# Start-up block: when the Activation queue begins zeroing the edge-row buffer, relative to the constant and weight loads

A Trainium2 kernel in raw Bass, reviewed for correctness before it was run.

## The reference

~~~python
import numpy as np
import jax
import jax.numpy as jnp
def _softmax(x, axis=-1):
    return jax.nn.softmax(x, axis=axis)
def _gelu(x):
    return jax.nn.gelu(x, approximate=True)
def _silu(x):
    return jax.nn.silu(x)
def _sigmoid(x):
    return jax.nn.sigmoid(x)
def _layernorm(x, axis=-1, eps=1e-05):
    m = jnp.mean(x, axis=axis, keepdims=True)
    v = jnp.var(x, axis=axis, keepdims=True)
    return (x - m) / jnp.sqrt(v + eps)
def _scatter_add(tgt, idx, src, axis=0):
    return tgt.at[idx].add(src)
def _segment_sum(src, seg, n):
    return jax.ops.segment_sum(src, seg, n)
kernel_name = 'mk_gnn_resnorm_d4_gnn_r8_a0bdeb'
def setup_inputs(seed: int=0):
    np.random.seed(seed)
    _w = jnp.asarray
    def _rec_inputs():
        import jax
        import jax.numpy as jnp
        _gk = jax.random.key(seed)
        x = -0.000202 + 1 * jax.random.normal(jax.random.fold_in(_gk, 1), (12500, 64), jnp.float32)
        src = jax.random.randint(jax.random.fold_in(_gk, 2), (400000,), 0, 12500, jnp.int32)
        dst = jax.random.randint(jax.random.fold_in(_gk, 3), (400000,), 0, 12500, jnp.int32)
        _o = jnp.argsort(dst, stable=True)
        src = src[_o]
        dst = dst[_o]
        edge_attr_64 = jax.random.uniform(jax.random.fold_in(_gk, 12), (400000, 64), jnp.float32, 0.0, 1)
        edge_weight = jax.random.uniform(jax.random.fold_in(_gk, 14), (400000,), jnp.float32, 0.0, 0.999998)
        return (x, src, dst, edge_attr_64, edge_weight)
    x, src, dst, edge_attr_64, edge_weight = _rec_inputs()
    def _L0_gnn_setup():
        import jax, jax.numpy as jnp
        import numpy as np
        N_NODES = 12500
        N_EDGES = 200000
        N_IN = 64
        N_OUT = 64
        key = jax.random.key(seed)
        k_x, k_w, k_src, k_dst, k_val = jax.random.split(key, 5)
        X = jax.random.normal(k_x, (N_NODES, N_IN), dtype=jnp.float32)
        limit = float(np.sqrt(6.0 / (N_IN + N_OUT)))
        W = jax.random.uniform(k_w, (N_IN, N_OUT), dtype=jnp.float32, minval=-limit, maxval=limit)
        edge_src = jax.random.randint(k_src, (N_EDGES,), 0, N_NODES, dtype=jnp.int32)
        edge_dst = jax.random.randint(k_dst, (N_EDGES,), 0, N_NODES, dtype=jnp.int32)
        edge_val = jax.random.uniform(k_val, (N_EDGES,), dtype=jnp.float32)
        return {'X': X, 'W': W, 'edge_val': edge_val, 'edge_src': edge_src, 'edge_dst': edge_dst}
    _L0_gnn_all = _L0_gnn_setup()
    _L0_gnn_in = {k: v for k, v in _L0_gnn_all.items() if k in ('W',)}
    del _L0_gnn_all
    def _L1_gnn_setup():
        import jax, jax.numpy as jnp
        import numpy as np
        N, E, D, K = (12500, 156250, 64, 64)
        key = jax.random.key(seed)
        ks = jax.random.split(key, 12)
        s = 1.0 / np.sqrt(D)
        return {'x': jax.random.normal(ks[0], (N, D), dtype=jnp.float32), 'i': jax.random.randint(ks[1], (E,), 0, N), 'j': jax.random.randint(ks[2], (E,), 0, N), 'rbf': jax.random.uniform(ks[3], (E, K), dtype=jnp.float32), 'Wf1': jax.random.uniform(ks[4], (D, K), jnp.float32, -s, s), 'bf1': jax.random.uniform(ks[5], (D,), jnp.float32, -s, s), 'Wf2': jax.random.uniform(ks[6], (D, D), jnp.float32, -s, s), 'bf2': jax.random.uniform(ks[7], (D,), jnp.float32, -s, s), 'Wl': jax.random.uniform(ks[8], (D, D), jnp.float32, -s, s), 'bl': jax.random.uniform(ks[9], (D,), jnp.float32, -s, s), 'gamma': jnp.ones((D,), jnp.float32), 'beta': jnp.zeros((D,), jnp.float32)}
    _L1_gnn_all = _L1_gnn_setup()
    _L1_gnn_in = {k: v for k, v in _L1_gnn_all.items() if k in ('Wf1', 'bf1', 'Wf2', 'bf2', 'Wl', 'bl', 'gamma', 'beta')}
    del _L1_gnn_all
    def _L2_gnn_setup():
        import jax, jax.numpy as jnp
        import numpy as np
        N_NODES = 12500
        N_EDGES = 125000
        D_IN = 64
        D_OUT = 64
        key = jax.random.key(seed)
        k1, k2, k3, k4, k5 = jax.random.split(key, 5)
        x = jax.random.normal(k1, (N_NODES, D_IN), dtype=jnp.float32)
        edge_index = jax.random.randint(k2, (2, N_EDGES), 0, N_NODES, dtype=jnp.int64)
        bound1 = float(np.sqrt(6.0 / D_IN)) * np.sqrt(2.0)
        bound2 = float(np.sqrt(6.0 / D_OUT)) * np.sqrt(2.0)
        W1 = jax.random.uniform(k3, (D_IN, D_OUT), minval=-bound1, maxval=bound1, dtype=jnp.float32)
        b1 = jnp.zeros((D_OUT,), dtype=jnp.float32)
        W2 = jax.random.uniform(k4, (D_OUT, D_OUT), minval=-bound2, maxval=bound2, dtype=jnp.float32)
        b2 = jnp.zeros((D_OUT,), dtype=jnp.float32)
        return {'x': x, 'edge_index': edge_index, 'W1': W1, 'b1': b1, 'W2': W2, 'b2': b2}
    _L2_gnn_all = _L2_gnn_setup()
    _L2_gnn_in = {k: v for k, v in _L2_gnn_all.items() if k in ('W1', 'b1', 'W2', 'b2')}
    del _L2_gnn_all
    def _L3_gnn_setup():
        import jax, jax.numpy as jnp
        import numpy as np
        N = 6250
        E = 100000
        DIN = 64
        DOUT = 64
        key = jax.random.key(seed)
        k1, k2, k3 = jax.random.split(key, 3)
        x = jax.random.normal(k1, (N, DIN), dtype=jnp.float32)
        edge_index = jax.random.randint(k2, (2, E), 0, N, dtype=jnp.int32)
        limit = float(np.sqrt(6.0 / (DIN + DOUT)))
        weight = jax.random.uniform(k3, (DIN, DOUT), dtype=jnp.float32, minval=-limit, maxval=limit)
        bias = jnp.zeros((DOUT,), dtype=jnp.float32)
        return {'x': x, 'edge_index': edge_index, 'weight': weight, 'bias': bias}
    _L3_gnn_all = _L3_gnn_setup()
    _L3_gnn_in = {k: v for k, v in _L3_gnn_all.items() if k in ('weight', 'bias')}
    del _L3_gnn_all
    return {'x': x, 'src': src, 'dst': dst, 'edge_attr_64': edge_attr_64, 'edge_weight': edge_weight, 'L0_gnn_W': _L0_gnn_in['W'], 'L1_gnn_Wf1': _L1_gnn_in['Wf1'], 'L1_gnn_bf1': _L1_gnn_in['bf1'], 'L1_gnn_Wf2': _L1_gnn_in['Wf2'], 'L1_gnn_bf2': _L1_gnn_in['bf2'], 'L1_gnn_Wl': _L1_gnn_in['Wl'], 'L1_gnn_bl': _L1_gnn_in['bl'], 'L1_gnn_gamma': _L1_gnn_in['gamma'], 'L1_gnn_beta': _L1_gnn_in['beta'], 'L2_gnn_W1': _L2_gnn_in['W1'], 'L2_gnn_b1': _L2_gnn_in['b1'], 'L2_gnn_W2': _L2_gnn_in['W2'], 'L2_gnn_b2': _L2_gnn_in['b2'], 'L3_gnn_weight': _L3_gnn_in['weight'], 'L3_gnn_bias': _L3_gnn_in['bias']}
def reference(x, src, dst, edge_attr_64, edge_weight, L0_gnn_W, L1_gnn_Wf1, L1_gnn_bf1, L1_gnn_Wf2, L1_gnn_bf2, L1_gnn_Wl, L1_gnn_bl, L1_gnn_gamma, L1_gnn_beta, L2_gnn_W1, L2_gnn_b1, L2_gnn_W2, L2_gnn_b2, L3_gnn_weight, L3_gnn_bias):
    import jax
    import jax.numpy as jnp
    def _L0_gnn_ref(X, W, edge_val, edge_src, edge_dst):
        import jax, jax.numpy as jnp
        import numpy as np
        N_NODES = 12500
        N_EDGES = 200000
        N_IN = 64
        N_OUT = 64
        h = X @ W
        msgs = h[edge_src] * edge_val[:, None]
        agg = jax.ops.segment_sum(msgs, edge_dst, num_segments=N_NODES)
        return jax.nn.relu(agg)
    def _L1_gnn_ref(x, i, j, rbf, Wf1, bf1, Wf2, bf2, Wl, bl, gamma, beta):
        import jax, jax.numpy as jnp
        import numpy as np
        N, E, D, K = (12500, 156250, 64, 64)
        Wxh = x @ Wl.T + bl
        h = jax.nn.silu(rbf @ Wf1.T + bf1)
        f_ij = h @ Wf2.T + bf2
        msg = f_ij * Wxh[j]
        agg = jax.ops.segment_sum(msg, i, num_segments=x.shape[0])
        y = x + agg
        mu = jnp.mean(y, axis=-1, keepdims=True)
        var = jnp.var(y, axis=-1, keepdims=True)
        return (y - mu) * jax.lax.rsqrt(var + 1e-05) * gamma + beta
    def _L2_gnn_ref(x, edge_index, W1, b1, W2, b2):
        import jax, jax.numpy as jnp
        import numpy as np
        N_NODES = 12500
        N_EDGES = 125000
        D_IN = 64
        D_OUT = 64
        src = edge_index[0]
        dst = edge_index[1]
        msgs = x[src]
        agg = jax.ops.segment_sum(msgs, dst, num_segments=N_NODES)
        h = x + agg
        h = jax.nn.relu(h @ W1 + b1)
        return h @ W2 + b2
    def _L3_gnn_ref(x, edge_index, weight, bias):
        import jax, jax.numpy as jnp
        import numpy as np
        N = 6250
        E = 100000
        DIN = 64
        DOUT = 64
        n = x.shape[0]
        row, col = (edge_index[0], edge_index[1])
        deg = jax.ops.segment_sum(jnp.ones_like(row, dtype=x.dtype), row, num_segments=n)
        dinv = jnp.where(deg > 0, jax.lax.rsqrt(deg), jnp.zeros_like(deg))
        xw = x @ weight
        msgs = (dinv[row] * dinv[col])[:, None] * xw[col]
        agg = jax.ops.segment_sum(msgs, row, num_segments=n)
        return agg + bias
    edge_index = jnp.stack([src, dst])
    x = _layernorm(x + _L0_gnn_ref(x, L0_gnn_W, edge_weight, src, dst), axis=-1)
    x = _layernorm(x + _L1_gnn_ref(x, src, dst, edge_attr_64, L1_gnn_Wf1, L1_gnn_bf1, L1_gnn_Wf2, L1_gnn_bf2, L1_gnn_Wl, L1_gnn_bl, L1_gnn_gamma, L1_gnn_beta), axis=-1)
    x = _layernorm(x + _L2_gnn_ref(x, edge_index, L2_gnn_W1, L2_gnn_b1, L2_gnn_W2, L2_gnn_b2), axis=-1)
    x = _layernorm(x + _L3_gnn_ref(x, edge_index, L3_gnn_weight, L3_gnn_bias), axis=-1)
    return x
_drawn_inputs = setup_inputs
def setup_inputs(seed=0):
    import zlib
    import numpy as np
    out = dict(_drawn_inputs(seed))
    spreads = {'L1_gnn_gamma': (1.0, 0.2),
     'L1_gnn_beta': (0.0, 0.1),
     'L2_gnn_b1': (0.0, 0.8),
     'L2_gnn_b2': (0.0, 0.8),
     'L3_gnn_bias': (0.0, 0.1)}
    factors = {}
    for name, (base, spread) in spreads.items():
        noise = np.random.default_rng([zlib.crc32(name.encode()), seed]).standard_normal(out[name].shape)
        drawn = base * np.exp(spread * noise) if base else spread * noise
        out[name] = jnp.asarray(drawn.astype(out[name].dtype))
    for name, factor in factors.items():
        out[name] = (out[name] * factor).astype(out[name].dtype)
    return out
~~~

## The kernel before

This version passed the check below.

Parts that the change does not touch are left out, as marked.

~~~python
import numpy as np
import concourse.bass as bass
from concourse import mybir
from contextlib import ExitStack, nullcontext
F32 = mybir.dt.float32
I32 = mybir.dt.int32
ALU = mybir.AluOpType
ACT = mybir.ActivationFunctionType
AX = mybir.AxisListType
NODES, EDGES, D = 12500, 400000, 64
P = 128
TILES = EDGES // P
GROUP = 25
TURNS = TILES // GROUP
CHUNK = 5
CHUNKS = GROUP // CHUNK
TABLES = CHUNK
AHEAD = 10
HALVES = ((0, 10), (10, 25))
NT = 100
ROWS = P * NT
PROWS = ROWS + P
ZR = -(-(PROWS // P) // CHUNK)
SHIFT = 7
BF16 = mybir.dt.bfloat16
PARTS = 3
CREDIT = 5
NCH = 20
WIN = 256
NW = -(-NODES // WIN)
NS = -(-NODES // P)
CELLS = NW * NS
LEAD = 4
FILLED = NW - 3 + LEAD + 1
SLOTS = FILLED * NS
RW = D + 4
HALF = NS // 2
CG = 7
GW = NS // CG
GH = GW // 2
QUARTER = NS * RW // 4
MAGIC = 1.5 * 2.0 ** 30
BC = 13
BT = BC * CHUNK
EPS = 1e-5
class Counter:
    def __init__(self, sem):
        self.sem, self.base = sem, 0
    def at(self, n):
        return n + self.base
def build(nc, a, out):
    ctx = ExitStack()
    with ctx:
        def sb(name, shape, dt=F32):
            return ctx.enter_context(nc.sbuf_tensor(name, shape, dt))
        def counter(name):
            return Counter(ctx.enter_context(nc.semaphore(name)))
        table = [nc.dram_tensor(f"node_table_{n}", (ROWS, D), F32, kind="Internal").ap() for n in range(4)]
        width = [D, D + 1, D, D]
        part = [[nc.dram_tensor(f"partial_{n}_{k}", (PROWS, width[n]), F32, kind="Internal").ap()
                 for k in range(TABLES)] for n in range(4)]
        row_d, rowf_d = ([nc.dram_tensor(f"{what}_{x}", (P, TILES), dt, kind="Internal").ap() for x in ("src", "dst")]
                         for what, dt in (("row", I32), ("rowf", F32)))
        hl_d = [nc.dram_tensor(f"partition_column_{x}", (2, EDGES), BF16, kind="Internal").ap() for x in ("src", "dst")]
        rowbuf = nc.dram_tensor("edge_rows", (P * SLOTS, RW), F32, kind="Internal").ap()
        rows_d = rowbuf.rearrange("(q c) d -> q (c d)", q=P)
        ew_d = nc.dram_tensor("edge_weight_of_cell", (P, CELLS), F32, kind="Internal").ap()
        srcpair_d, dstpair_d = (nc.dram_tensor(f"edge_{x}_pairs", (P, CELLS * 2), BF16, kind="Internal").ap()
                                for x in ("src", "dst"))
        rowx_d = [nc.dram_tensor(f"edge_row_{x}", (1, CELLS * P), BF16, kind="Internal").ap() for x in ("src", "dst")]
        ident = sb("ident", [P, P])
        upper = sb("upper", [P, P])
        identb = sb("identb", [P, P], BF16)
        iota2 = sb("iota2", [P, 2])
        iotab = sb("iotab", [P, WIN], BF16)
        upper_index = sb("upper_index", [P, 1])
        iotas = sb("iotas", [P, NS], BF16)
        zerob = sb("zerob", [P, 2 * (PARTS * D + 1)], BF16)
        negb = sb("negb", [P, P], BF16)
        trib = sb("trib", [P, P], BF16)
        ones = sb("ones", [P, P])
        onesb = sb("onesb", [P, P], BF16)
        strides = sb("strides", [2, P], BF16)
        w0d, wld, wf1d, wf2d, w1d, w2d, w3d = (sb(f"{x}d", [P, P]) for x in ("w0", "wl", "wf1", "wf2", "w1", "w2", "w3"))
        bf1d, b1d = sb("bf1d", [P, 1]), sb("b1d", [P, 1])
        SUMMED = ("bf2", "bl", "b2")
        bias_r = sb("bias_rest", [1, 1 + PARTS, len(SUMMED), D])
        bias_p = sb("bias_parts", [1, PARTS, len(SUMMED), D], BF16)
        bias_b = sb("bias_b", [PARTS, len(SUMMED), D], BF16)
        bf2b, blb, b2b = (bias_b[:, i, :] for i in range(len(SUMMED)))
        flag = sb("flag", [1, 2], I32)
        trash = sb("trash", [P, 1])
        zeros = sb("zeros", [P, QUARTER])
        gamma = sb("gamma", [P, D])
        beta = sb("beta", [P, D])
        bias3 = sb("bias3", [P, D])
        xr = sb("x_rows", [P, NT * D])
        tab3 = sb("tab3", [P, NT, PARTS, D], BF16)
        acc = sb("acc", [P, NT, D + 1])
        dinv = sb("dinv", [P, NT])
        psum = ctx.enter_context(nc.psum_tensor("ps", [P, 8 * 512], F32))
        psb = [psum[:, n * 512:(n + 1) * 512] for n in range(8)]
        settled = ctx.enter_context(nc.semaphore("settled"))
        s_const = counter("s_const")
        s_load = counter("s_load")
        s_zero = counter("s_zero")
        s_diag = counter("s_diag")
        s_clear = counter("s_clear")
        def settle(eng):
            eng.sem_inc(settled, 1)
        loads = [(bias_r[:, 0, i, :], a[name]) for i, name in enumerate(SUMMED)] + [
            (gamma[:, :], a["gamma"].to_broadcast([P, D])), (beta[:, :], a["beta"].to_broadcast([P, D])),
            (bias3[:, :], a["bias3"].to_broadcast([P, D])),
            (xr[:, :], a["x"])]
        weights = ((w0d, "L0_gnn_W"), (wld, "WlT"), (wf1d, "Wf1T"), (wf2d, "Wf2T"), (w1d, "L2_gnn_W1"),
                   (w2d, "L2_gnn_W2"), (w3d, "L3_gnn_weight"))
        blocks = [(w[u * D:(u + 1) * D, u * D:(u + 1) * D], a[name]) for w, name in weights for u in range(2)] + [
            (w[u * D:(u + 1) * D, :], a[name]) for w, name in ((bf1d, "bf1"), (b1d, "b1")) for u in range(2)]
        def clear_quarter(act, w, q):
            act.dma_start(rows_d[:, bass.ds(w * (NS * RW) + q * QUARTER, QUARTER)], zeros[:, :]).then_inc(s_clear.sem, 16)
        with nc.Block() as block:
            @block.sync
            def _(sp):
                for dst, src in loads:
                    sp.dma_start(dst, src).then_inc(s_load.sem, 16)
                sp.wait_ge(s_zero.sem, len(weights))
                for dst, src in blocks:
                    sp.dma_start(dst, src).then_inc(s_diag.sem, 16)
                sp.wait_ge(s_zero.sem, len(weights) + 2 * PARTS)
                for m in range(PARTS):
                    sp.dma_start(bias_b[m:m + 1, :, :], bias_p[:, m, :, :]).then_inc(s_diag.sem, 16)
                sp.wait_ge(s_load.sem, 16 * len(loads))
                sp.wait_ge(s_diag.sem, 16 * (len(blocks) + PARTS))
            @block.scalar
            def _(act):
                act.wait_ge(s_const.sem, 12)
                for w in range(LEAD):
                    for q in range(4):
                        clear_quarter(act, w, q)
            @block.gpsimd
            def _(pool):
                pool.memset(ident[:, :], 0.0).then_inc(s_const.sem, 1)
                pool.memset(upper[:, :], 1.0).then_inc(s_const.sem, 1)
                pool.memset(zeros[:, :], 0.0).then_inc(s_const.sem, 1)
                pool.memset(ones[:, :], 1.0).then_inc(s_const.sem, 1)
                pool.memset(onesb[:, :], 1.0).then_inc(s_const.sem, 1)
                pool.iota(iota2[:, :], pattern=[[P, 2]], base=1, channel_multiplier=1,
                          allow_small_or_imprecise_dtypes=True).then_inc(s_const.sem, 1)
                pool.iota(iotab[:, :], pattern=[[1, WIN]], base=1, channel_multiplier=0,
                          allow_small_or_imprecise_dtypes=True).then_inc(s_const.sem, 1)
                pool.iota(trash[:, :], pattern=[[0, 1]], base=ROWS, channel_multiplier=1,
                          allow_small_or_imprecise_dtypes=True).then_inc(s_const.sem, 1)
                pool.memset(strides[:, :], 1.0).then_inc(s_const.sem, 1)
                pool.memset(zerob[:, :], 0.0).then_inc(s_const.sem, 1)
                pool.iota(iotas[:, :], pattern=[[1, NS]], base=0, channel_multiplier=0,
                          allow_small_or_imprecise_dtypes=True).then_inc(s_const.sem, 1)
                pool.iota(upper_index[:, :], pattern=[[0, 1]], base=-(P + 1), channel_multiplier=-1,
                          allow_small_or_imprecise_dtypes=True).then_inc(s_const.sem, 1)
                pool.wait_ge(s_const.sem, 12)
                pool.memset(strides[0:1, :], float(NT)).then_inc(s_const.sem, 1)
                pool.affine_select(out=ident[:, :], in_=ident[:, :], compare_op=ALU.not_equal, fill=1.0,
                                   base=0, pattern=[[-1, P]], channel_multiplier=1).then_inc(s_const.sem, 1)
                pool.affine_select(out=upper[:, :], in_=upper[:, :], compare_op=ALU.is_ge, fill=0.0,
                                   base=0, pattern=[[1, P]], channel_multiplier=-1).then_inc(s_const.sem, 1)
                pool.wait_ge(s_const.sem, 15)
                pool.tensor_scalar(negb[:, :], ident[:, :], -1.0, None, ALU.mult).then_inc(s_const.sem, 1)
                pool.tensor_scalar(trib[:, :], ident[:, :], 1023.0, None, ALU.mult).then_inc(s_const.sem, 1)
                pool.wait_ge(s_const.sem, 17)
                pool.tensor_tensor(trib[:, :], trib[:, :], upper[:, :], ALU.add).then_inc(s_const.sem, 1)
                pool.memset(acc[:, :, :], 0.0).then_inc(s_const.sem, 1)
                pool.wait_ge(s_const.sem, 19)
            @block.vector
            def _(dve):
                for w, _name in weights:
                    dve.memset(w[:, :], 0.0).then_inc(s_zero.sem, 1)
                dve.wait_ge(s_load.sem, 16 * len(loads))
                for m in range(PARTS):
                    n = len(weights) + 2 * m
                    rest, piece = bias_r[:, m, :, :], bias_p[:, m, :, :]
                    dve.tensor_copy(piece, rest).then_inc(s_zero.sem, 1)
                    dve.wait_ge(s_zero.sem, n + 1)
                    dve.tensor_tensor(bias_r[:, m + 1, :, :], rest, piece, ALU.subtract).then_inc(s_zero.sem, 1)
                    dve.wait_ge(s_zero.sem, n + 2)
        turns = "o (r e) -> r (o e)"
        def loop(eng, start, end):
            return nc.Fori(start, end, engines=bass.OrderedEngineSet([eng.engine]), hint_back_edge=True)
        def under(eng, which):
            return eng.If(eng.value_load(flag[0:1, which:which + 1], min_val=0, max_val=1))
        def fill_piece(n, k, q):
            W, rows = width[n], PROWS // P
            lo, hi = q * ZR, min((q + 1) * ZR, rows)
            return part[n][k].rearrange("(p a) w -> p (a w)", p=P)[:, lo * W:hi * W], (hi - lo) * W
        def half_of(c):
            return 0 if c * CHUNK < HALVES[0][1] else 1
        def wait(eng, cnt_, r, n_, per=CHUNKS, credit=CREDIT):
            eng.wait_ge(cnt_.sem, r * per + (cnt_.at(credit + n_)))
        def dma_wait(eng, cnt_, r, m=1):
            eng.wait_ge(cnt_.sem, r * (16 * m) + cnt_.at(16 * m))
        def cols(src, r, h, m=1):
            lo, hi = HALVES[h]
            return src[:, bass.ds(r * (GROUP * m) + lo * m, (hi - lo) * m)]
        def spread_rows(pe, hl, c):
            lo, hi = c * CHUNK * P, (c + 1) * CHUNK * P
            pe.matmul(psb[0][:, :], strides[:, :], hl[:, lo:lo + 4 * P], start=True, stop=True)
            return pe.matmul(psb[1][:, 0:P], strides[:, :], hl[:, lo + 4 * P:hi], start=True, stop=True)
        PAIRS = CHUNK // 2
        def filter_buffers(make):
            return (make("ea2", [P, CHUNKS, PAIRS * P]), make("ea1", [D, CHUNKS, P]), make("hT", [P, (PAIRS + 1) * P]))
        def load_attributes(sp, ea2, ea1, r, h, count):
            lo, hi = HALVES[h][0] // CHUNK, HALVES[h][1] // CHUNK
            for buf, src, m in ((ea2, a["ea2"], PAIRS * P), (ea1, a["ea1"], P)):
                sp.dma_start(buf[:, lo:hi, :].rearrange("p c e -> p (c e)"),
                             src[:, bass.ds(r * (CHUNKS * m) + lo * m, (hi - lo) * m)]).then_inc(count.sem, 16)
        def filter_first(pe, f1, ea2, ea1, c):
            pe.matmul(f1[:, 0:PAIRS * P], wf1d[:, :], ea2[:, c, :], start=True, stop=True)
            return pe.matmul(f1[0:D, PAIRS * P:(PAIRS + 1) * P], wf1d[0:D, 0:D], ea1[:, c, :], start=True, stop=True)
        def filter_silu(act, f1, hT):
            act.activation(hT[:, 0:PAIRS * P], f1[:, 0:PAIRS * P], ACT.Silu, bias=bf1d[:, 0:1])
            rest = slice(PAIRS * P, (PAIRS + 1) * P)
            return act.activation(hT[0:D, rest], f1[0:D, rest], ACT.Silu, bias=bf1d[0:D, 0:1])
        def filter_second(pe, f2, hT):
            pe.matmul(f2, onesb[0:PARTS, :], bf2b[:, :].unsqueeze(1).to_broadcast([PARTS, CHUNK, D]), start=True, stop=False)
            for q in range(PAIRS):
                pe.matmul(f2[:, 2 * q * D:2 * (q + 1) * D], hT[:, q * P:(q + 1) * P], wf2d[:, :], start=False, stop=False)
            return pe.matmul(f2[:, 2 * PAIRS * D:CHUNK * D], hT[0:D, PAIRS * P:(PAIRS + 1) * P], wf2d[0:D, 0:D],
                             start=False, stop=True)
        n_sems = {name: counter(f"node_{name}") for name in ("dve", "act", "pe", "pool")}
        n_store = counter("node_store")
        QUEUES = NT // NCH
        GROUPS = ((0, 8), (8, 16), (16, 20))
        def node_stage(n, last=False):
            ectx = ExitStack()
            with ectx:
                def sbn(name, shape, dt=F32):
                    return ectx.enter_context(nc.sbuf_tensor(f"{name}_n{n}", shape, dt))
                ys = [sbn(f"y{q}", [P, NCH, D])[:, :, :] for q in range(QUEUES)]
                ts = [sbn(f"t{q}", [P, NCH, D])[:, :, :] for q in range(QUEUES)]
                sts = [sbn(f"st{q}", [P, 6, NCH]) for q in range(QUEUES)]
                xTs = [sbn(f"xT{b}", [P, 4 * P]) for b in range(2)]
                hTs = [sbn(f"hT{b}", [P, 4 * P]) for b in range(2)]
                psT, psH, psO = psb[0:2], psb[2:4], psb[4:8]
                xv = xr[:, :].rearrange("p (t d) -> p t d", d=D)
                steps = []
                number = {k: c.base for k, c in n_sems.items()}
                def do(name, waits, make):
                    number[name] += 1
                    steps.append((name, [w for w in waits if w], make))
                    return (name, number[name])
                done = [None] * QUEUES
                def chain(q, name, make, extra=()):
                    done[q] = do(name, [done[q], *extra], make)
                    return done[q]
                def bcast(s, m=NCH):
                    return s.unsqueeze(2).to_broadcast([P, m, D])
                def rows(v, m=NCH):
                    return v.unsqueeze(1).to_broadcast([P, m, D])
                woven = []
                def weave():
                    for w in range(len(woven) + max(map(len, woven), default=0)):
                        for g in range(len(woven)):
                            if 0 <= w - g < len(woven[g]):
                                woven[g][w - g]()
                    woven.clear()
                def chained(q, *links):
                    woven.append([lambda name=name, make=make: chain(q, name, make) for name, make in links])
                def norm_first(q):
                    y, t, st = ys[q], ts[q], sts[q]
                    chained(q, ("dve", lambda e: e.tensor_reduce(st[:, 0, :], y, AX.X, ALU.add)),
                            ("dve", lambda e: e.tensor_scalar(st[:, 1, :], st[:, 0, :], 1.0 / D, None, ALU.mult)),
                            ("dve", lambda e: e.tensor_tensor(y, y, bcast(st[:, 1, :]), ALU.subtract)),
                            ("act", lambda e: e.activation(t, y, ACT.Square)))
                def norm_second(q, dst):
                    y, t, st = ys[q], ts[q], sts[q]
                    chained(q, ("dve", lambda e: e.tensor_reduce(st[:, 2, :], t, AX.X, ALU.add)),
                            ("dve", lambda e: e.tensor_scalar(st[:, 3, :], st[:, 2, :], 1.0 / D, EPS, ALU.mult, ALU.add)),
                            ("act", lambda e: e.activation(st[:, 2, :], st[:, 3, :], ACT.Sqrt)),
                            ("dve", lambda e: e.reciprocal(st[:, 3, :], st[:, 2, :])),
                            ("dve", lambda e: e.tensor_tensor(dst, y, bcast(st[:, 3, :]), ALU.mult)))
                count = [0]
                read = {}
                def transposed(src, m, after, b):
                    for k in range(0, m, 2):
                        p = do("pe", [after, read.get(("psT", b))],
                               lambda e, k=k: e.transpose(psT[b][:, k // 2 * P:(k // 2 + 1) * P],
                                                          src[:, k:k + 2, :].rearrange("p t d -> p (t d)"), ident[:, :]))
                    read["psT", b] = do("act", [p, read.get(("xT", b))],
                                        lambda e: e.activation(xTs[b][:, 0:m // 2 * P], psT[b][:, 0:m // 2 * P], ACT.Copy))
                    return read["psT", b]
                def product(xT, name, m, after, g, w, bias=None):
                    b, o = g % 2, g % 4
                    if bias is not None:
                        do("pe", [read.get(("psO", o))],
                           lambda e: e.matmul(psO[o][:, 0:m * D], onesb[0:PARTS, :],
                                              bias[:, :].unsqueeze(1).to_broadcast([PARTS, m, D]), start=True, stop=False))
                    for k in range(m // 2):
                        p = do("pe", [after, read.get(("psO", o))],
                               lambda e, k=k: e.matmul(psO[o][:, k * P:(k + 1) * P], xT[b][:, k * P:(k + 1) * P], w[:, :],
                                                       start=bias is None, stop=bias is None or k == m // 2 - 1))
                    read[name, b] = p
                    return p, psO[o][:, 0:m * D].rearrange("p (m d) -> p m d", d=D)
                def sums(q):
                    xq, y, st = xv[:, q * NCH:(q + 1) * NCH, :], ys[q], sts[q]
                    agg = acc[:, q * NCH:(q + 1) * NCH, 0:D]
                    dv = dinv[:, q * NCH:(q + 1) * NCH]
                    if n == 1:
                        chain(q, "dve", lambda e: e.scalar_tensor_tensor(out=y, in0=agg, scalar=0.0, in1=xq,
                                                                         op0=ALU.max, op1=ALU.add))
                    elif n == 4:
                        chain(q, "dve", lambda e: e.tensor_tensor(y, agg, bcast(dv), ALU.mult))
                        chain(q, "dve", lambda e: e.tensor_tensor(y, y, rows(bias3[:, :]), ALU.add))
                        chain(q, "dve", lambda e: e.tensor_tensor(y, y, xq, ALU.add))
                    else:
                        chain(q, "dve", lambda e: e.tensor_tensor(y, agg, xq, ALU.add))
                    if n == 2:
                        deg = acc[:, q * NCH:(q + 1) * NCH, D]
                        chain(q, "dve", lambda e: e.tensor_scalar(st[:, 4, :], deg, 1.0, None, ALU.max))
                        sd = do("act", [done[q]], lambda e: e.activation(st[:, 5, :], st[:, 4, :], ACT.Sqrt))
                        chain(q, "dve", lambda e: e.reciprocal(st[:, 4, :], st[:, 5, :]), [sd])
                        chain(q, "dve", lambda e: e.tensor_scalar(st[:, 5, :], deg, 0.5, None, ALU.is_gt))
                        chain(q, "dve", lambda e: e.tensor_tensor(dv, st[:, 4, :], st[:, 5, :], ALU.mult))
                def affine(q):
                    xq, y = xv[:, q * NCH:(q + 1) * NCH, :], ys[q]
                    chained(q, ("pool", lambda e: e.tensor_tensor(y, y, rows(gamma[:, :]), ALU.mult)),
                            ("pool", lambda e: e.tensor_tensor(y, y, rows(beta[:, :]), ALU.add)),
                            ("dve", lambda e: e.tensor_tensor(y, y, xq, ALU.add)))
                def mlp(q):
                    for lo, hi in GROUPS:
                        woven.append(mlp_group(q, lo, hi, count[0], done[q]))
                        count[0] += 1
                def mlp_group(q, lo, hi, g, made):
                    m, b, y, v = hi - lo, g % 2, ys[q][:, lo:hi, :], {}
                    def turn():
                        v["ax"] = transposed(y, m, made, b)
                    def hidden():
                        p = do("pe", [v["ax"], read.get(("psH", b))],
                               lambda e: e.matmul(psH[b][:, 0:m // 2 * P], w1d[:, :], xTs[b][:, 0:m // 2 * P],
                                                  start=True, stop=True))
# ... lines 338 to 392 left out
                }[n]
                for wave in range(QUEUES + len(sections) - 1):
                    for s in range(len(sections) - 1, -1, -1):
                        if 0 <= wave - s < QUEUES:
                            sections[s](wave - s)
# ... lines 398 to 451 left out
        def fused():
            fctx = ExitStack()
            with fctx:
                def sbf(name, shape, dt=F32):
                    return fctx.enter_context(nc.sbuf_tensor(f"f_{name}", shape, dt))
# ... lines 457 to 511 left out
                LOADS = ((0, 7), (7, BC))
                FIRST, LAST = 2, NW + 1
# ... lines 514 to 952 left out
        def far_index_stage():
            ictx = ExitStack()
            with ictx:
                def sbi(name, shape, dt=F32):
                    return ictx.enter_context(nc.sbuf_tensor(name, shape, dt))
# ... lines 958 to 970 left out
                with nc.Block() as block:
                    @block.vector
                    def _(dve):
                        with under(dve, 1):
                            for x in range(2):
                                dve.wait_ge(x_in.sem, x_in.at(32 * (x + 1)))
                                for k, make in enumerate(makes):
                                    make(dve).then_inc(x_dve.sem, 1)
                                    dve.wait_ge(x_dve.sem, x_dve.at(x * len(makes) + k + 1))
                    @block.sync
                    def _(sp):
                        with under(sp, 1):
                            for x, name in enumerate(("src", "dst")):
                                sp.dma_start(raw[:, :], a[f"{name}T"]).then_inc(x_in.sem, 16)
                                sp.dma_start(rawt[:, :], a[name]).then_inc(x_in.sem, 16)
                                sp.wait_ge(x_dve.sem, x_dve.at(len(makes) * (x + 1)))
                                sp.dma_start(row_d[x], raw[:, :]).then_inc(x_stored.sem, 16)
                                sp.dma_start(rowf_d[x], rowf[:, :]).then_inc(x_stored.sem, 16)
# ... lines 989 to 1001 left out
        VW = PARTS * D
        x_whole, x_rest = (counter(f"x_{x}_done") for x in ("whole", "rest"))
        BANKS = -(-CG // 2)
# ... lines 1005 to 1012 left out
        RING = 7
        LEAD_PIECES = RING - 1
        PIECES = HALF
        COPIES = ((0, 3), (3, 5), (5, 7))
        def sum_pass(n):
            ectx = ExitStack()
            with ectx:
                def sbe(name, shape, dt=F32):
                    return ectx.enter_context(nc.sbuf_tensor(f"x_{name}_{n}", shape, dt))
# ... lines 1022 to 1161 left out
        RUN = 7
        RUNS = NW // RUN
        BUFFER = (0, 1, 0, 1, 0, 1, 2)
        SPANS = ((0, 2), (2, 4), (4, 6), (6, 7))
        AHEAD_HOT = 2
        WROW = 2 * PARTS * D * 2
# ... lines 1168 to 1179 left out
        def read_pass(n):
            V = VW
            MB = BANKS
            TAKEN = 1
            ectx = ExitStack()
            with ectx:
                def sbe(name, shape, dt=F32):
                    return ectx.enter_context(nc.sbuf_tensor(f"x_{name}_{n}", shape, dt))
# ... lines 1188 to 1201 left out
                with nc.Block() as block:
                    @block.sync
                    def _(sp):
# ... lines 1205 to 1214 left out
                        def reload(t, g, w):
                            for h in range(len(SPANS)):
                                reach(sp, x_hot, t, SPANS[h][1])
                                settle(sp)
# ... lines 1219 to 1227 left out
                        with under(sp, 0):
                            for h in range(len(SPANS)):
                                load_row(0, 0, h)
                                load_pairs(0, 0, h)
# ... lines 1232 to 1459 left out
        SETS = ((0, 2), (2, 4), (0, 2), (2, 3))
        def filter_pass(n):
            V = VW + 1
            ectx = ExitStack()
            with ectx:
                def sbe(name, shape, dt=F32):
                    return ectx.enter_context(nc.sbuf_tensor(f"x_{name}_{n}", shape, dt))
# ... lines 1467 to 1480 left out
                with nc.Block() as block:
                    @block.sync
                    def _(sp):
# ... lines 1484 to 1499 left out
                        def reload(t, g, w):
                            for h in range(len(SPANS)):
                                reach(sp, x_hot, t, SPANS[h][1])
                                settle(sp)
# ... lines 1504 to 1512 left out
                        with under(sp, 0):
                            for h in range(len(SPANS)):
                                load_row(0, 0, h)
                                load_pairs(0, 0, h)
# ... lines 1517 to 1730 left out
        def far_pass(n, gx, sx, ew_d=None, filtered=False):
            W = width[n]
            made = ew_d is not None or filtered
            ectx = ExitStack()
            with ectx:
                def sbe(name, shape, dt=F32):
                    return ectx.enter_context(nc.sbuf_tensor(f"{name}_{n}", shape, dt))
# ... lines 1738 to 1979 left out
        def far_collect(n):
            cctx = ExitStack()
            with cctx:
                pin = [cctx.enter_context(nc.sbuf_tensor(f"fpin{k}_{n}", [P, NCH, width[n]], F32)) for k in range(TABLES)]
# ... lines 1984 to 2028 left out
def kernel(**inputs):
# ... lines 2030 to 2055 left out
    for name, v in laid.items():
        v = _np.ascontiguousarray(v)
        arrays[f"in_{name}"] = v
        args[name] = nc.dram_tensor(f"in_{name}", v.shape, _mybir.dt.from_np(v.dtype), kind="ExternalInput").ap()
    out = nc.dram_tensor("out_rows", (P, NT * D), _mybir.dt.float32, kind="ExternalOutput").ap()
# ... lines 2061 to 2064 left out
~~~

## The change

The start-up block loads constants, node features and weights from the SP queue, while the Activation queue zeroes the first `LEAD` windows of the DRAM edge-row buffer. The change holds the Activation queue until the SP loads and the weight-block copies have landed. The large zeroing stores then no longer compete with those loads for the shared DMA engines. The zeroing itself, its size and its completion counter stay as they were.

~~~diff
--- before.py
+++ after.py
@@ -133,8 +133,10 @@
                 sp.wait_ge(s_diag.sem, 16 * (len(blocks) + PARTS))
             @block.scalar
             def _(act):
                 act.wait_ge(s_const.sem, 12)
+                act.wait_ge(s_load.sem, 16 * len(loads))
+                act.wait_ge(s_diag.sem, 16 * len(blocks))
                 for w in range(LEAD):
                     for q in range(4):
                         clear_quarter(act, w, q)
             @block.gpsimd
~~~

## The check

The check is the build for the chip, then a run in the instruction-level simulator with its race detector on. The run must end, and the outputs must be finite and agree with the reference within bounds. The ways it can end:

A. it passes
B. a data race: two accesses to the same memory (SBUF, PSUM or DRAM) that nothing orders, a PSUM bank conflict among them
C. a semaphore race: a wait that different increments can meet, or an increment or clear that is not ordered with a wait and can change what the wait sees
D. deadlock or hang: instructions wait on each other for ever, whether the build finds the cycle, the simulator stops, or the run times out
E. NaN or inf turns up in an output or on the way
F. wrong values: finite, but they differ from the reference by more than the check allows
G. a read of memory that was never written or still holds another tile's data, or an access out of bounds
H. the build refuses the kernel: no space, an operand or instruction that the hardware rules do not allow, or a check of the builder such as low-precision accumulation
I. the chip stops the program with an error

## The review, before the run

The edit adds two waits to the Activation stream of the first block. No instruction is removed and no address, shape or dtype changes. The risk lies in the two wait values and in progress.

**Progress.** Activation now waits on `s_load` and `s_diag`, both raised only by DMAs that SP issues. SP waits on `s_zero`, which the Vector engine raises. The Vector engine waits on `s_load` and on its own `s_zero`. Nothing in this block waits on `s_clear` or on Activation, so there is no cycle.
- `loads` has 3 + 3 + 1 = 7 entries, so `s_load` ends at 112 and the new wait asks for 112.
- `blocks` has 7·2 + 2·2 = 18 entries. The new wait asks `s_diag` for 288, and the counter ends at 16·(18 + 3) = 336.
- Both values are reachable.

**Data.** `clear_quarter` reads `zeros` and writes `rows_d`. The memset of `zeros` is one of the first twelve `s_const` increments, and `act.wait_ge(s_const.sem, 12)` still precedes the stores. Later users of the cleared rows depend on `s_clear`, whose increments are unchanged in number. Starting later only adds order, so no new access pair is left unordered.

**`s_const` at 12.** Pool issues twelve increments, waits for 12, and only then issues the next. No later increment can stand in for an earlier one, so this wait is sound.

**`s_load` at 112.** This is the counter's full total. No other DMA raises it in this block, so only all seven loads together can meet the wait.

**`s_diag` at 288.** This is the doubtful place. Two groups of DMAs raise the counter. SP first issues the 18 copies in `blocks`. It then executes `sp.wait_ge(s_zero.sem, len(weights) + 2 * PARTS)` and issues three copies into `bias_b`, each with `.then_inc(s_diag.sem, 16)`.

The wait between the groups is on `s_zero` at 7 + 6 = 13. That value says the Vector engine has finished the bias splitting, which itself needed `s_load` at 112. It says nothing about the 18 block copies. SP never waits for `s_diag` at 288 before it issues the bias copies.

All 21 DMAs can therefore be in flight on one counter, and 288 is a partial total. For example, 17 block copies (272) plus one bias copy (16) give 288 with a weight block still missing. Partial per-engine increments offer many more combinations.

Sharing the SP queue does not repair this. The Trainium skill's "DMA: Bandwidth & Descriptors" page says completion is not FIFO per issuing engine, and that two DMAs in flight on one semaphore can meet a threshold before the earlier one has landed.

The version before had only one `s_diag` wait, SP's final `16 * (len(blocks) + PARTS)`, which is the full total and unambiguous. The new wait is the first at an intermediate value. A sound wait would ask for the full 336, or SP would wait for 288 before the bias copies, or these would have their own counter.

Activation uses none of the weight data in this block, so an early release harms no value here. The fault is in the semaphore protocol, which a race detector can report without any wrong byte. In simulated time the blocks may well land before the bias copies are issued. That is timing, not an ordering edge.

**What could still make it pass.** The detector might treat DMAs of one queue as completing in order. In that case 288 could only mean the 18 blocks. The visible code gives no proof either way, because its other visible DMA waits either take a full total or gate the next issue.

**Numerics, space and builder rules.** Nothing is allocated and no operand changes. The two extra waits are ordinary sequencer waits.

The place that deserves the least trust is `act.wait_ge(s_diag.sem, 16 * len(blocks))`.

Chances: A 24%, B 2%, C 69%, D 2%, E 0.5%, F 1%, G 0.5%, H 0.5%, I 0.5%.

Forecast: C

## The result

The version failed with a semaphore race.

~~~text
SemaphoreRace: SP (I-79) increments semaphore 104:s_diag from 288 to 304 and is not ordered after Activation (I-89)'s wait for it >= 288, which can be met by SP (I-60) (incremented it to 16), SP (I-61) (incremented it to 32), SP (I-62) (incremented it to 48), SP (I-63) (incremented it to 64), SP (I-64) (incremented it to 80), SP (I-65) (incremented it to 96), SP (I-66) (incremented it to 112), SP (I-67) (incremented it to 128), SP (I-68) (incremented it to 144), SP (I-69) (incremented it to 160), SP (I-70) (incremented it to 176), SP (I-71) (incremented it to 192), SP (I-72) (incremented it to 208), SP (I-73) (incremented it to 224), SP (I-74) (incremented it to 240), SP (I-75) (incremented it to 256), SP (I-76) (incremented it to 272), SP (I-77) (incremented it to 288) and also by SP (I-61) (incremented it to 32), SP (I-62) (incremented it to 48), SP (I-63) (incremented it to 64), SP (I-64) (incremented it to 80), SP (I-65) (incremented it to 96), SP (I-66) (incremented it to 112), SP (I-67) (incremented it to 128), SP (I-68) (incremented it to 144), SP (I-69) (incremented it to 160), SP (I-70) (incremented it to 176), SP (I-71) (incremented it to 192), SP (I-72) (incremented it to 208), SP (I-73) (incremented it to 224), SP (I-74) (incremented it to 240), SP (I-75) (incremented [cut]
~~~

## The repair

A later version passed the same check. Against the failing version:

~~~diff
--- before.py
+++ after.py
@@ -129,19 +129,19 @@
                 sp.wait_ge(s_zero.sem, len(weights) + 2 * PARTS)
                 for m in range(PARTS):
                     sp.dma_start(bias_b[m:m + 1, :, :], bias_p[:, m, :, :]).then_inc(s_diag.sem, 16)
                 sp.wait_ge(s_load.sem, 16 * len(loads))
                 sp.wait_ge(s_diag.sem, 16 * (len(blocks) + PARTS))
             @block.scalar
             def _(act):
                 act.wait_ge(s_const.sem, 12)
                 act.wait_ge(s_load.sem, 16 * len(loads))
-                act.wait_ge(s_diag.sem, 16 * len(blocks))
+                act.wait_ge(s_diag.sem, 16 * (len(blocks) + PARTS))
                 for w in range(LEAD):
                     for q in range(4):
                         clear_quarter(act, w, q)
             @block.gpsimd
             def _(pool):
                 pool.memset(ident[:, :], 0.0).then_inc(s_const.sem, 1)
                 pool.memset(upper[:, :], 1.0).then_inc(s_const.sem, 1)
                 pool.memset(zeros[:, :], 0.0).then_inc(s_const.sem, 1)
                 pool.memset(ones[:, :], 1.0).then_inc(s_const.sem, 1)
~~~

## Why

The fault is `act.wait_ge(s_diag.sem, 16 * len(blocks))`, which waits for a partial total of a counter that two groups of DMAs raise with nothing ordering the second group's increments after the first group's.

`blocks` holds 7·2 weight copies and 2·2 bias-column copies, 18 in all, so the wait asks for 288. SP issues these 18 copies, each with `.then_inc(s_diag.sem, 16)`. It then executes `sp.wait_ge(s_zero.sem, len(weights) + 2 * PARTS)` and issues three copies into `bias_b` on the same counter. The counter ends at 16·(18 + 3) = 336.

The wait between the groups is on `s_zero` at 13. It is met once the Vector engine has done its seven memsets and the six bias-splitting steps. None of those steps waits for `s_diag`, so the three bias copies can be issued while block copies are still in flight.

The message follows from this. The increments of I-60 to I-77 run from 16 to 288. That is eighteen steps, so they are the 18 block copies in issue order. I-79, which goes "from 288 to 304", is therefore the first bias copy.

The detector says that I-79 "is not ordered after Activation (I-89)'s wait for it >= 288". It lists one set of increments that can meet the wait, I-60 to I-77. The printed part of a second set begins at I-61, so I-60 is missing at its head. Seventeen block copies give only 272, so a set without I-60 needs at least one bias increment. The message is cut before it names that one.

The missing I-60 also shows that the detector does not take copies on one queue as completing in issue order.

The version before had a single wait on `s_diag` in this block, SP's `sp.wait_ge(s_diag.sem, 16 * (len(blocks) + PARTS))`. It asks for the full 336, which only all 21 copies together can reach.

The repair changes one line: Activation now waits for `16 * (len(blocks) + PARTS)`, also 336. No increment of this block is left over that could stand in for another or arrive after the wait. Exactly one set of increments meets it, so this is a cure and not a way to quiet the check. It keeps the stated aim, since the zeroing stores still start after the weight blocks have landed; they now also wait for the three bias copies.

The larger wait adds no deadlock. In the block, the bias copies depend on `s_zero` at 13, which the Vector engine reaches after `s_load` is at 112. Nothing on that path waits for Activation or for `s_clear`.

The other added line, `act.wait_ge(s_load.sem, 16 * len(loads))`, has nothing to do with the failure. It asks for 112, the full total of seven loads, and it stands unchanged in the version that passed.

Two other repairs would follow the same reasoning, both not run: a wait by SP for 288 before the bias copies, or a separate counter for them.

The evidence does not show that the wait was ever met early in simulated time: I-60 to I-77 had taken the counter to 288 before I-79 raised it. The detector reports a missing order, not an observed wrong release.

## On a chip

The early release could happen on a chip: the Trainium skill's "DMA: Bandwidth & Descriptors" page says that with two DMAs in flight on one semaphore, the later one's increments can fill the count before the earlier one has landed. In this block it would only start the zeroing stores sooner, because they read `zeros`, which `act.wait_ge(s_const.sem, 12)` already guards, and they read no weight block. That second point rests on the code shown, and no chip run is shown.

## The review in hindsight

The review forecast C and named the failing line. The deciding step was to ask what stands between the two groups of increments rather than only whether 288 is reachable. It found that the wait between them is on `s_zero` at 13, and that this "says nothing about the 18 block copies". Its example, "17 block copies (272) plus one bias copy (16) give 288", is the kind of alternative set that the message begins to list before it is cut.

It left one point open: "The detector might treat DMAs of one queue as completing in order." The visible code could not settle this. The message does, because its second set leaves out the first copy issued. The first remedy the review offered, to "ask for the full 336", is the one the passing version uses.

## What to carry to other kernels

When a wait is added on an existing semaphore, list every increment of that semaphore, including those issued after the ones the wait is meant to cover. Where the wait has to show that DMA copies have landed, a value below the full total is safe only if the later increments are ordered after the earlier ones have landed or after the wait itself; sharing a DMA queue does not give that order, and a wait on a different semaphore between the groups gives it only if the value it waits for cannot be reached before the earlier ones have landed or before the wait itself. Waiting for the full total passed here. A semaphore race can be reported even when the waiting engine reads none of the data concerned.
